# Gather buffer for the expert results moved into the finished attention buffers, with one slot per unit and a reworked gather loop

A Trainium2 kernel in raw Bass, reviewed for correctness before it was run.

## The reference

~~~python
import numpy as np
import jax
import jax.numpy as jnp
def _softmax(x, axis=-1):
    return jax.nn.softmax(x, axis=axis)
def _gelu(x):
    return jax.nn.gelu(x, approximate=True)
def _silu(x):
    return jax.nn.silu(x)
def _sigmoid(x):
    return jax.nn.sigmoid(x)
def _layernorm(x, axis=-1, eps=1e-05):
    m = jnp.mean(x, axis=axis, keepdims=True)
    v = jnp.var(x, axis=axis, keepdims=True)
    return (x - m) / jnp.sqrt(v + eps)
def _scatter_add(tgt, idx, src, axis=0):
    return tgt.at[idx].add(src)
def _segment_sum(src, seg, n):
    return jax.ops.segment_sum(src, seg, n)
kernel_name = 'mk_xattn_ffn_d1_seqx_r8_6a6c9f'
def setup_inputs(seed: int=0):
    np.random.seed(seed)
    _w = jnp.asarray
    def _rec_inputs():
        import jax
        import jax.numpy as jnp
        _rk = jax.random.key(seed)
        x = -0.0003929 + 0.9999 * jax.random.normal(jax.random.fold_in(_rk, 1), (16, 256, 128), jnp.float32)
        _lenS = 256 - jax.random.randint(jax.random.fold_in(_rk, 7), (16,), 0, max(1, 256 // 4) + 1, jnp.int32)
        _lenS2 = 1601 - jax.random.randint(jax.random.fold_in(_rk, 8), (16,), 0, max(1, 1601 // 4) + 1, jnp.int32)
        _ctx_1024P = jax.random.normal(jax.random.fold_in(_rk, 11), (16, 16, 128), jnp.float32)
        _ctx_1024c = jax.random.dirichlet(jax.random.fold_in(_rk, 511), 0.3 * jnp.ones((16,), jnp.float32), (16, 1601))
        _ctx_1024t = jnp.einsum('bsk,bkd->bsd', _ctx_1024c, _ctx_1024P)
        _ctx_1024t = _ctx_1024t * jax.lax.rsqrt(jnp.mean(jnp.square(_ctx_1024t)) + 1e-12) * 0.953939
        ctx_1024 = 2.81802e-05 + 1.00001 * (_ctx_1024t + 0.3 * jax.random.normal(jax.random.fold_in(_rk, 611), (16, 1601, 128), jnp.float32))
        _validS = jnp.arange(256)[None, :] < _lenS[:, None]
        _validS2 = jnp.arange(1601)[None, :] < _lenS2[:, None]
        _causal = jnp.tril(jnp.ones((256, 256), dtype=bool))
        mask_BxS2_ik0 = jnp.where(jnp.broadcast_to(_validS2[:, :], (16, 1601)), 0, 1).astype(jnp.int32)
        return (x, ctx_1024, mask_BxS2_ik0)
    x, ctx_1024, mask_BxS2_ik0 = _rec_inputs()
    def _L0_xattn_setup():
        import jax, jax.numpy as jnp
        import numpy as np
        D = 128
        NEG = -1000000000.0
        key = jax.random.key(seed)
        ks = jax.random.split(key, 9)
        B, Lq, Lk, d = (8, 256, 256, D)
        s = 1.0 / np.sqrt(d)
        return {'hm_tokens': jax.random.normal(ks[0], (B, Lq, d), jnp.float32), 'text_tokens': jax.random.normal(ks[1], (B, Lk, d), jnp.float32), 'text_mask': jax.random.randint(ks[2], (B, Lk), 0, 2, jnp.int32), 'Wq': jax.random.normal(ks[3], (d, d), jnp.float32) * s, 'bq': jnp.zeros((d,), jnp.float32), 'Wk': jax.random.normal(ks[4], (d, d), jnp.float32) * s, 'bk': jnp.zeros((d,), jnp.float32), 'Wv': jax.random.normal(ks[5], (d, d), jnp.float32) * s, 'bv': jnp.zeros((d,), jnp.float32)}
    _L0_xattn_all = _L0_xattn_setup()
    _L0_xattn_in = {k: v for k, v in _L0_xattn_all.items() if k in ('Wq', 'bq', 'Wk', 'bk', 'Wv', 'bv')}
    del _L0_xattn_all
    def _L0_ffn_setup():
        import jax, jax.numpy as jnp
        import numpy as np
        DIM = 128
        HIDDEN = 256
        N_EXPERTS = 8
        TOP_K = 2
        EPS = 1e-06
        def rms_norm(x, scale, eps=EPS):
            ms = jnp.mean(jnp.square(x.astype(jnp.float32)), axis=-1, keepdims=True)
            s = scale.astype(jnp.float32) * jax.lax.rsqrt(ms + eps)
            return x * s.astype(x.dtype)
        def moe_linear(xf, ids, W):
            E = W.shape[0]
            out = jnp.zeros((xf.shape[0], W.shape[1]), dtype=xf.dtype)
            for e in range(E):
                out = out + jnp.where((ids == e)[:, None], xf @ W[e].T, 0.0)
            return out
        key = jax.random.key(seed)
        k1, k2, k3, k4 = jax.random.split(key, 4)
        x = jax.random.normal(k1, (4, 512, DIM), dtype=jnp.float32)
        norm_scale = jnp.ones((DIM,), dtype=jnp.float32)
        w_router = jax.random.normal(k2, (N_EXPERTS, DIM), dtype=jnp.float32) / np.sqrt(DIM)
        lim_up = np.sqrt(6.0 / (DIM + 2 * HIDDEN))
        w_up = jax.random.uniform(k3, (N_EXPERTS, 2 * HIDDEN, DIM), dtype=jnp.float32, minval=-lim_up, maxval=lim_up)
        lim_dn = np.sqrt(6.0 / (HIDDEN + DIM))
        w_down = jax.random.uniform(k4, (N_EXPERTS, DIM, HIDDEN), dtype=jnp.float32, minval=-lim_dn, maxval=lim_dn)
        return {'x': x, 'norm_scale': norm_scale, 'w_router': w_router, 'w_up': w_up, 'w_down': w_down}
    _L0_ffn_all = _L0_ffn_setup()
    _L0_ffn_in = {k: v for k, v in _L0_ffn_all.items() if k in ('norm_scale', 'w_router', 'w_up', 'w_down')}
    del _L0_ffn_all
    return {'x': x, 'ctx_1024': ctx_1024, 'mask_BxS2_ik0': mask_BxS2_ik0, 'L0_xattn_Wq': _L0_xattn_in['Wq'], 'L0_xattn_bq': _L0_xattn_in['bq'], 'L0_xattn_Wk': _L0_xattn_in['Wk'], 'L0_xattn_bk': _L0_xattn_in['bk'], 'L0_xattn_Wv': _L0_xattn_in['Wv'], 'L0_xattn_bv': _L0_xattn_in['bv'], 'L0_ffn_norm_scale': _L0_ffn_in['norm_scale'], 'L0_ffn_w_router': _L0_ffn_in['w_router'], 'L0_ffn_w_up': _L0_ffn_in['w_up'], 'L0_ffn_w_down': _L0_ffn_in['w_down']}
def reference(x, ctx_1024, mask_BxS2_ik0, L0_xattn_Wq, L0_xattn_bq, L0_xattn_Wk, L0_xattn_bk, L0_xattn_Wv, L0_xattn_bv, L0_ffn_norm_scale, L0_ffn_w_router, L0_ffn_w_up, L0_ffn_w_down):
    import jax
    import jax.numpy as jnp
    def _L0_xattn_ref(hm_tokens, text_tokens, text_mask, Wq, bq, Wk, bk, Wv, bv):
        import jax, jax.numpy as jnp
        import numpy as np
        D = 128
        NEG = -1000000000.0
        d = hm_tokens.shape[-1]
        Q = hm_tokens @ Wq + bq
        K = text_tokens @ Wk + bk
        V = text_tokens @ Wv + bv
        scores = jnp.einsum('bqd,bkd->bqk', Q, K) / jnp.sqrt(jnp.float32(d))
        scores = jnp.where(text_mask[:, None, :] == 0, jnp.float32(NEG), scores)
        attn = jax.nn.softmax(scores, axis=-1)
        return jnp.einsum('bqk,bkd->bqd', attn, V)
    def _L0_ffn_ref(x, norm_scale, w_router, w_up, w_down):
        import jax, jax.numpy as jnp
        import numpy as np
        DIM = 128
        HIDDEN = 256
        N_EXPERTS = 8
        TOP_K = 2
        EPS = 1e-06
        def rms_norm(x, scale, eps=EPS):
            ms = jnp.mean(jnp.square(x.astype(jnp.float32)), axis=-1, keepdims=True)
            s = scale.astype(jnp.float32) * jax.lax.rsqrt(ms + eps)
            return x * s.astype(x.dtype)
        def moe_linear(xf, ids, W):
            E = W.shape[0]
            out = jnp.zeros((xf.shape[0], W.shape[1]), dtype=xf.dtype)
            for e in range(E):
                out = out + jnp.where((ids == e)[:, None], xf @ W[e].T, 0.0)
            return out
        B, S, D = x.shape
        skip = x
        xn = rms_norm(x, norm_scale)
        scores = (xn @ w_router.T).astype(jnp.float32)
        scores_topk, idx = jax.lax.top_k(scores, TOP_K)
        weights = jax.nn.softmax(scores_topk, axis=-1)
        xf = jnp.broadcast_to(xn[..., None, :], (B, S, TOP_K, D)).reshape(-1, D)
        ids = idx.reshape(-1)
        up = moe_linear(xf, ids, w_up)
        u, gate = jnp.split(up, 2, axis=-1)
        h = u * jax.nn.silu(gate)
        down = moe_linear(h, ids, w_down)
        down = down.reshape(B, S, TOP_K, D)
        out = jnp.sum(down * weights[..., None].astype(down.dtype), axis=-2)
        return out + skip
    x = x + _L0_xattn_ref(_layernorm(x, axis=-1), ctx_1024, mask_BxS2_ik0, L0_xattn_Wq, L0_xattn_bq, L0_xattn_Wk, L0_xattn_bk, L0_xattn_Wv, L0_xattn_bv)
    x = x + _L0_ffn_ref(_layernorm(x, axis=-1), L0_ffn_norm_scale, L0_ffn_w_router, L0_ffn_w_up, L0_ffn_w_down)
    return x
_drawn_inputs = setup_inputs
def setup_inputs(seed=0):
    import zlib
    import numpy as np
    out = dict(_drawn_inputs(seed))
    spreads = {'L0_xattn_bq': (0.0, 0.357),
     'L0_xattn_bk': (0.0, 0.8),
     'L0_xattn_bv': (0.0, 0.1),
     'L0_ffn_norm_scale': (1.0, 0.2)}
    factors = {}
    for name, (base, spread) in spreads.items():
        noise = np.random.default_rng([zlib.crc32(name.encode()), seed]).standard_normal(out[name].shape)
        drawn = base * np.exp(spread * noise) if base else spread * noise
        out[name] = jnp.asarray(drawn.astype(out[name].dtype))
    for name, factor in factors.items():
        out[name] = (out[name] * factor).astype(out[name].dtype)
    return out
~~~

## The kernel before

This version passed the check below.

Parts that the change does not touch are left out, as marked.

~~~python
from contextlib import ExitStack
import concourse.bass as bass
from concourse import mybir
F32 = mybir.dt.float32
I32 = mybir.dt.int32
U32 = mybir.dt.uint32
ALU = mybir.AluOpType
ACT = mybir.ActivationFunctionType
AX = mybir.AxisListType
P = 128
LN_EPS = 1e-5
RMS_EPS = 1e-6
MASKED = -1e30
LOWEST = -3.4e38
BANK = 512
def wait(eng, sem, value):
    if not isinstance(value, int) or value > 0:
        eng.wait_ge(sem, value)
def xattn_moe(nc, x, ctx_rows, ctx_cols, mask, wq, wk_t, wv, bq, bk, bv, norm_scale, w_router_t,
              w_up_t, w_down_t, out):
    B, SQ, D = x.shape
    SK = ctx_rows.shape[1]
    E, _, H2 = w_up_t.shape
    H = H2 // 2
    QT = SQ // P
    UNITS = B * QT
    TOK = B * SQ
    KT = -(-SK // P)
    TAIL = SK - (KT - 1) * P
    GROUPS = -(-KT // 4)
    HC = H // P
    SCALE = float(D) ** -0.5
    assert D == P and QT == 2 and B % 2 == 0 and B >= 6 and GROUPS == 4 and TAIL < P and HC == 2 and E == 8
    PAIRS = B // 2
    RING = 4
    TOP_K = 2
    GROUPS_D = 2
    GU = [UNITS * 5 // 8, UNITS * 3 // 8]
    GB = [TOP_K * n + E for n in GU]
    NB = sum(GB)
    FIRST_UNIT = [0, GU[0]]
    FIRST_BLOCK = [0, GB[0]]
    GOT = 12
    CH = 4
    SB = 2 * CH
    CHUNKS = [n // CH for n in GB]
    READY = GU[0] + 4
    SPLIT = READY // 4
    SCATTERS = 3
    assert NB % SB == 0 and GB[0] % CH == 0 and CHUNKS[0] % 2 == 0 and 1 < SPLIT < PAIRS
    def batch_part(t):
        return P if t < KT - 1 else TAIL
    x_tiles = x.rearrange("b (t p) d -> b p t d", p=P)
    out_tiles = out.rearrange("b (t p) d -> p (b t) d", p=P)
    rows_in = [nc.dram_tensor(f"rows_in{g}", [GB[g] * P, D], F32, kind="Internal").ap() for g in range(GROUPS_D)]
    rows_out = [nc.dram_tensor(f"rows_out{g}", [GB[g] * P, D], F32, kind="Internal").ap() for g in range(GROUPS_D)]
    mbias_dram = nc.dram_tensor("mbias_dram", [B, SK], F32, kind="Internal").ap()
    st = ExitStack()
    with st:
        def sb(name, shape, dt=F32):
            return st.enter_context(nc.sbuf_tensor(name, shape, dt))
        def sem(name):
            return st.enter_context(nc.semaphore(name))
        wq_sb = sb("wq_sb", [P, D])
        wkt_sb = sb("wkt_sb", [P, D])
        wv_sb = sb("wv_sb", [P, D])
        wr_sb = sb("wr_sb", [P, E])
        wup_sb = sb("wup_sb", [P, E, H2])
        wdn_sb = sb("wdn_sb", [P, E, HC, D])
        bq_col = sb("bq_col", [P, 1])
        bk_col = sb("bk_col", [P, 1])
        bv_rows = sb("bv_rows", [P, D])
        norm_rows = sb("norm_rows", [P, D])
        ident = sb("ident", [P, P])
        spare = sb("spare", [P, 8])
        minus_half = sb("minus_half", [P, QT])
        iota_i = sb("iota_i", [P, E], I32)
        iota_f = sb("iota_f", [P, E])
        x_in = sb("x_in", [P, 2, QT, D])
        xn1 = sb("xn1", [P, 2, QT, D])
        ctx_sb = sb("ctx_sb", [P, 2, KT, D])
        ctxt_sb = sb("ctxt_sb", [P, 2, SK])
        mask_i = sb("mask_i", [B, SK], I32)
        mbias_rows = sb("mbias_rows", [B, SK])
        mbias = sb("mbias", [P, 2, SK])
        xt_sb = sb("xt_sb", [P, SQ])
        qt_sb = sb("qt_sb", [P, SQ])
        gt_sb = sb("gt_sb", [P, 2, SQ])
        qbk = sb("qbk", [P, 2, QT])
        st1 = sb("st1", [P, QT, 6])
        mv1 = sb("mv1", [P, QT, 2])
        ve1 = sb("ve1", [P, QT])
        rstd1 = sb("rstd1", [P, QT])
        scores = sb("scores", [P, 2, SK])
        probs = sb("probs", [P, 2, SK])
        probs_t = sb("probs_t", [P, 2, KT * P])
        smax = sb("smax", [P, RING])
        smax2 = sb("smax2", [P, RING])
        ebias = sb("ebias", [P, RING])
        esum = sb("esum", [P, RING])
        rsum = sb("rsum", [P, RING])
        o_t = sb("o_t", [P, 2, P])
        x1 = sb("x1", [P, RING, D])
        st2 = sb("st2", [P, 6])
        mv2 = sb("mv2", [P, 2])
        ve2 = sb("ve2", [P, 1])
        ms = sb("ms", [P, 1])
        rstd2 = sb("rstd2", [P, 1])
        y = sb("y", [P, 2, D])
        ysq = sb("ysq", [P, D])
        ss = sb("ss", [P, 1])
        rrms = sb("rrms", [P, 1])
        xn2 = sb("xn2", [P, 2, D])
        xnt = sb("xnt", [P, 2, P])
        logits = sb("logits", [P, E])
        top = sb("top", [P, 8])
        top_i = sb("top_i", [P, 8], U32)
        top_f = sb("top_f", [P, 2, 2])
        sdiff = sb("sdiff", [P, 1])
        e2 = sb("e2", [P, 2, 1])
        den = sb("den", [P, 1])
        hot = sb("hot", [P, TOP_K, UNITS, E])
        gate_all = sb("gate_all", [P, UNITS, TOP_K])
        xn2_all = sb("xn2_all", [P, UNITS, D])
        base_all = sb("base_all", [P, UNITS, D])
        place = sb("place", [P, TOP_K, UNITS], I32)
        ones = sb("ones", [P, P])
        before = sb("before", [P, P])
        zeros = sb("zeros", [P, D])
        keep = [sb(f"keep{g}", [P, E, GU[g]]) for g in range(GROUPS_D)]
        count_i = sb("count_i", [P, GB[0]], I32)
        count_f = sb("count_f", [P, GB[0]])
        rows128 = sb("rows128", [P, GU[0]])
        rank = sb("rank", [P, GU[0] * E])
        total = sb("total", [P, E * GU[0]])
        upto = sb("upto", [P, E * GU[0]])
        filled = sb("filled", [P, E * GU[0]])
        blocks = sb("blocks", [P, E])
        blocks_end = sb("blocks_end", [P, E])
        first = sb("first", [P, E * GU[0]])
        spot = sb("spot", [P, GU[0] * E])
        spot_k = sb("spot_k", [P, TOP_K, GU[0] * E])
        place_f = sb("place_f", [P, TOP_K, GU[0]])
        past = sb("past", [P, GB[0], E])
        owner_f = sb("owner_f", [P, GB[0]])
        owner = sb("owner", [P, NB], I32)
        blk_x = sb("blk_x", [P, 2, CH, D])
        blk_xt = sb("blk_xt", [P, 2, P])
        th = sb("th", [P, 2, H])
        sg = sb("sg", [P, 2, H])
        hid = sb("hid", [P, 2, H])
        hid_t = sb("hid_t", [P, 2, HC * P])
        blk_y = sb("blk_y", [P, 2, CH, D])
        got = sb("got", [P, GOT, TOP_K, D])
        ps = st.enter_context(nc.psum_tensor("ps", [P, 8, BANK], F32))
        ps_scores = ps[:, 0:4, :].rearrange("p a b -> p (a b)")
        ps_turn = ps[:, 4:6, :]
        ps_o = ps[:, 6, :]
        ps_misc = ps[:, 7, :]
        s_consts = sem("consts_loaded")
        s_experts = sem("experts_loaded")
        s_mbias = [sem(f"mbias_loaded{j}") for j in range(2)]
        s_x = [sem(f"x_loaded{j}") for j in range(2)]
        s_ctx = [sem(f"ctx_loaded{j}") for j in range(2)]
        s_ctxt = [sem(f"ctxt_loaded{j}") for j in range(2)]
        s_mask = sem("mask_loaded")
        s_mrows = sem("mask_bias_made")
        s_mstore = sem("mask_bias_stored")
        s_stored = sem("stored")
        s_cleared = sem("rows_cleared")
        s_blk = [sem(f"block_rows_loaded{j}") for j in range(2)]
        s_ybuf = [sem(f"result_buffer_stored{j}") for j in range(2)]
        s_scat = [sem(f"rows_scattered{g}") for g in range(GROUPS_D)]
        s_got = [sem(f"rows_gathered{n}") for n in range(GOT)]
        s_pool = sem("pool_consts_set")
        s_ident = sem("ident_ready")
        s_xb = sem("x_plus_bv_ready")
        s_base = sem("base_ready")
        s_keep = sem("xn2_kept")
        s_zeros = sem("zeros_set")
        s_tables = sem("dispatch_tables_set")
        s_scores = sem("scores_ready")
        s_turned = sem("probs_turned")
        s_pv = sem("pv_done")
        s_attn = sem("attn_ready")
        s_xt = sem("xt_ready")
        s_qt = sem("qt_ready")
        s_gt = sem("gt_ready")
        s_rt = sem("rt_ready")
        s_logits = sem("logits_ready")
        s_rank = sem("rank_ready")
        s_bxt = sem("block_turned")
        s_up = sem("up_ready")
        s_ht = sem("hidden_turned")
        s_down = sem("down_ready")
        s_exp = sem("exp_done")
        s_pt_act = sem("probs_t_by_act")
        s_ot = sem("o_t_ready")
# ... lines 199 to 244 left out
        PLAN_STEPS = 13
        s_owner = sem("owners_ready")
        s_part = sem("first_choice_added")
        s_final = sem("result_ready")
        block = st.enter_context(nc.Block())
        def is_unit(u):
            return not isinstance(u, int) or 0 <= u < UNITS
        def is_block(m):
            return not isinstance(m, int) or 0 <= m < NB
        def run(eng, slot, first_group, before_steps, step, second_group):
            for k in range(4):
                slot(0, k)
            with eng.Fori(1, SPLIT) as i:
                for k in range(4):
                    slot(i, k)
            for n in range(4 * SPLIT, UNITS):
                if n == READY:
                    first_group()
# ... lines 263 to 281 left out
        def _(sp):
            def load(i, j, first=False):
# ... lines 284 to 292 left out
                sp.dma_start(mbias[:, j], mbias_dram[b].partition_broadcast(P)).then_inc(s_mbias[j], 16)
                wait(sp, s_pv, QT * (b - 1))
                sp.dma_start(ctx_sb[:, j, 0:KT - 1],
                             ctx_rows[b][0:(KT - 1) * P].rearrange("(t p) d -> p t d", p=P)).then_inc(s_ctx[j], 16)
                sp.dma_start(ctx_sb[0:TAIL, j, KT - 1], ctx_rows[b][(KT - 1) * P:SK]).then_inc(s_ctx[j], 16)
            sp.dma_start(mask_i[:], mask).then_inc(s_mask, 16)
            for dst, src in ((wq_sb[:], wq), (wkt_sb[:], wk_t), (bq_col[:], bq), (bk_col[:], bk)):
# ... lines 300 to 314 left out
            in_chunks = [t.rearrange("(c t p) d -> c p t d", t=CH, p=P) for t in rows_in]
            out_chunks = [t.rearrange("(c t p) d -> c p t d", t=CH, p=P) for t in rows_out]
            def load_chunk(c, i, j):
                g = 0 if c < CHUNKS[0] else 1
# ... lines 319 to 324 left out
            def chunk_pairs(i, n):
                with sp.Fori(i, n) as i2:
                    for j in range(2):
                        load_chunk(2 * i + 2, i2 + 1, j)
                        store_chunk(2 * i, i2, j)
            sp.wait_ge(s_scat[0], 16 * TOP_K * GU[0])
            for j in range(2):
                load_chunk(j, 0, j)
            LAST, END = CHUNKS[0] // 2, sum(CHUNKS) // 2
            chunk_pairs(0, LAST - 1)
            sp.wait_ge(s_scat[1], 16 * TOP_K * GU[1])
            for j in range(2):
                load_chunk(2 * LAST + j, LAST, j)
                store_chunk(2 * LAST - 2 + j, LAST - 1, j)
            chunk_pairs(LAST, END - 1)
            for j in range(2):
                store_chunk(2 * END - 2 + j, END - 1, j)
            for u in range(0, UNITS, 4):
                sp.wait_ge(s_final, u + 4)
                sp.dma_start(out_tiles[:, u:u + 4], base_all[:, u:u + 4]).then_inc(s_stored, 16)
            sp.wait_ge(s_stored, 16 * UNITS // 4)
        N_CONSTS = 8 * 16
        @block.gpsimd
        def _(pool):
# ... lines 349 to 360 left out
            def slot_first(i, k):
                u = 4 * i + k
                if is_unit(u - 2):
                    pool.wait_ge(s_y, u - 1)
                    pool.tensor_tensor(base_all[:, bass.ds(u - 2, 1)],
                                       x1[:, (k - 2) % 4:(k - 2) % 4 + 1], y[:, (k - 2) % 2:(k - 2) % 2 + 1],
                                       ALU.add).then_inc(s_base, 1)
# ... lines 368 to 382 left out
            def scatter(g, n):
                u, c = FIRST_UNIT[g] + n // TOP_K, n % TOP_K
                if n == 0:
                    pool.wait_ge(s_cleared, 16 * GROUPS_D)
                    pool.wait_ge(s_place, g + 1)
                    pool.wait_ge(s_keep, FIRST_UNIT[g] + GU[g])
                pool.indirect_dma_start(rows_in[g], bass.IndirectOffsetOnAxis(ap=place[:, c, u:u + 1], axis=0),
                                        xn2_all[:, u], None).then_inc(s_scat[g], 16)
            pool.memset(zeros[:], 0.0).then_inc(s_zeros, 1)
            pool.memset(ident[:], 0.0).then_inc(s_pool, 1)
# ... lines 393 to 399 left out
            rstd_of_x(0, 1)
            pool.memset(ones[:], 1.0).then_inc(s_tables, 1)
            for g in range(GROUPS_D):
                pool.memset(keep[g][:], 1.0).then_inc(s_tables, 1)
            pool.iota(count_i[:], pattern=[[1, GB[0]]], base=0, channel_multiplier=0).then_inc(s_tables, 1)
            pool.wait_ge(s_tables, 4)
            for g in range(GROUPS_D):
                pool.memset(keep[g][:, :, 0:1], 0.0).then_inc(s_tables, 1)
            pool.affine_select(out=before[:], in_=ones[:], compare_op=ALU.is_gt, fill=0.0, base=0,
                               pattern=[[1, P]], channel_multiplier=-1).then_inc(s_tables, 1)
            pool.tensor_copy(count_f[:], count_i[:]).then_inc(s_tables, 1)
            pool.wait_ge(s_tables, 8)
            pool.tensor_scalar(rows128[:], count_f[:, 0:GU[0]], float(P), None, ALU.mult).then_inc(s_tables, 1)
            pool.wait_ge(s_consts, N_CONSTS)
            make_xb(0, 0)
            for k in range(4):
                slot_first(0, k)
                slot_second(0, k)
            with pool.Fori(1, SPLIT) as i:
                for k in range(4):
                    slot_first(i, k)
                    slot_second(i, k)
            def scatters(sent):
                end = min(sent + SCATTERS, TOP_K * GU[0])
                for n in range(sent, end):
                    scatter(0, n)
                return end
            sent = 0
            for i in range(SPLIT, PAIRS + 1):
                for k in range(4):
                    slot_first(i, k)
                    if READY < 4 * i + k:
                        sent = scatters(sent)
                    slot_second(i, k)
                    if READY <= 4 * i + k:
                        sent = scatters(sent)
            assert sent == TOP_K * GU[0]
            for n in range(TOP_K * GU[1]):
                scatter(1, n)
            for u in range(UNITS):
                g = 0 if u < GU[0] else 1
                if u == FIRST_UNIT[g]:
                    for j in range(2):
                        pool.wait_ge(s_ybuf[j], 16 * sum(CHUNKS[:g + 1]) // 2)
                wait(pool, s_final, u - GOT + 1)
                for c in range(TOP_K):
                    pool.indirect_dma_start(got[:, u % GOT, c], None, rows_out[g],
                                            bass.IndirectOffsetOnAxis(ap=place[:, c, u:u + 1], axis=0)).then_inc(s_got[u % GOT], 16)
        @block.scalar
        def _(act):
            act.wait_ge(s_mrows, 1)
            act.dma_start(mbias_dram, mbias_rows[:]).then_inc(s_mstore, 16)
            act.wait_ge(s_consts, N_CONSTS)
            def prep_xt(i, j):
                b = 2 * i + j
                act.wait_ge(s_xt, b + 1)
                wait(act, s_qt, b)
                act.activation(xt_sb[:], ps_misc[:, 0:SQ], ACT.Copy).then_inc(s_xtc, 1)
            def prep_qt(i, j):
                b = 2 * i + j
                act.wait_ge(s_qt, b + 1)
                wait(act, s_gt, b)
                act.activation(qt_sb[:], ps_misc[:, 0:SQ], ACT.Identity, bias=bq_col[:]).then_inc(s_qtc, 1)
            def exp_unit(i, k):
                u = 4 * i + k
                act.wait_ge(s_ebias, u + 1)
                wait(act, s_turned, GROUPS * (u - 1))
                wait(act, s_rsum, u - 3)
                act.activation(probs[:, k % 2], scores[:, k % 2], ACT.Exp, bias=ebias[:, k:k + 1], scale=SCALE,
                               accum_out=esum[:, k:k + 1]).then_inc(s_exp, 1)
            def slot(i, k):
                u = 4 * i + k
                nxt = (i, k // 2 + 1) if k < 2 else (i + 1, 0)
                prep = k % 2 == 0 and is_unit(u + 2)
                if prep:
                    prep_xt(*nxt)
                if is_unit(u):
                    wait(act, s_pv, u - 1)
                    for g in range(GROUPS - 1):
                        if g == 2 and prep:
                            prep_qt(*nxt)
                        act.wait_ge(s_turned, GROUPS * u + g + 1)
                        act.activation(probs_t[:, k % 2, g * BANK:(g + 1) * BANK], ps_turn[:, g % 2],
                                       ACT.Copy).then_inc(s_pt_act, 1)
                if is_unit(u + 1):
                    exp_unit(*((i, k + 1) if k < 3 else (i + 1, 0)))
                if is_unit(u):
                    act.wait_ge(s_pv, u + 1)
                    wait(act, s_attn, u - 1)
                    act.activation(o_t[:, k % 2], ps_o[:, 0:P], ACT.Copy).then_inc(s_ot, 1)
                if is_unit(u - 3):
# ... lines 491 to 506 left out
            def step(i, k):
# ... lines 508 to 514 left out
                if is_block(m - 1):
                    act.wait_ge(s_ht, m)
                    wait(act, s_down, m - 2)
                    act.activation(hid_t[:, (k - 1) % 2], ps[:, 4 + (k - 1) % 2, 0:HC * P], ACT.Copy).then_inc(s_htc, 1)
            run(act, slot, lambda: None, lambda: block_xt(0, 0), step, [])
        @block.vector
        def _(dve):
# ... lines 522 to 534 left out
            def ln1_var(i, j):
                dve.wait_ge(s_mv1, 2 * i + j + 1)
                dve.tensor_scalar(ve1[:], mv1[:, :, 1], LN_EPS, None, ALU.add).then_inc(s_ve1, 1)
            def ln1_norm(i, j):
                b = 2 * i + j
                dve.wait_ge(s_rs1, b + 1)
                wait(dve, s_xt, b - 1)
                for t in range(QT):
                    last = dve.tensor_scalar(xn1[:, j, t], x_in[:, j, t], mv1[:, t, 0:1], rstd1[:, t:t + 1],
                                             ALU.subtract, ALU.mult)
                last.then_inc(s_xn1, 1)
            def prep_gt(i, j):
# ... lines 547 to 552 left out
            def maximum(i, k):
# ... lines 554 to 556 left out
                dve.wait_ge(s_mbias[j], 16 * (i + 1))
                wait(dve, s_exp, u - 1)
                take_waits(1)
                dve.tensor_tensor_reduce(out=scores[:, k % 2], in0=ps_scores[:, 0:SK], in1=mbias[:, j], scale=1.0,
                                         scalar=LOWEST, op0=ALU.add, op1=ALU.max,
                                         accum_out=smax[:, k:k + 1]).then_inc(s_max, 1)
            def bias_sum(i, k):
# ... lines 564 to 567 left out
                dve.tensor_scalar(smax2[:, k:k + 1], smax[:, k:k + 1], qbk[:, j, k % 2:k % 2 + 1], -SCALE, ALU.add,
                                  ALU.mult).then_inc(s_max2, 1)
            def bias(i, k):
                u = 4 * i + k
                dve.wait_ge(s_max2, u + 1)
                dve.scalar_tensor_tensor(ebias[:, k:k + 1], qbk[:, k // 2, k % 2:k % 2 + 1], SCALE, smax2[:, k:k + 1],
                                         ALU.mult, ALU.add).then_inc(s_ebias, 1)
            def post_sum(i, kk):
                u = 4 * i + kk
                r = kk % RING
                dve.wait_ge(s_exp, u + 1)
                dve.reciprocal(rsum[:, r:r + 1], esum[:, r:r + 1]).then_inc(s_rsum, 1)
            def post(i, kk):
# ... lines 581 to 584 left out
                dve.wait_ge(s_xb, (2 * i + kk // 2 + 1))
                dve.scalar_tensor_tensor(x1[:, r], ps_o[:, 0:D], rsum[:, r:r + 1], x1[:, r], ALU.mult,
                                         ALU.add).then_inc(s_x1, 1)
            def ln2_stats(i, kk):
# ... lines 589 to 595 left out
            def ln2_var(i, kk):
                dve.wait_ge(s_mv2, 4 * i + kk + 1)
                dve.tensor_scalar(ve2[:], mv2[:, 1:2], LN_EPS, None, ALU.add).then_inc(s_ve2, 1)
            def ln2_norm(i, kk):
                u = 4 * i + kk
                dve.wait_ge(s_rs2, u + 1)
                wait(dve, s_base, u - 1)
                dve.tensor_scalar(y[:, kk % 2], x1[:, kk % RING], mv2[:, 0:1], rstd2[:], ALU.subtract,
                                  ALU.mult).then_inc(s_y, 1)
            def rms_sum(i, kk):
                u = 4 * i + kk
                dve.wait_ge(s_y, u + 1)
                dve.tensor_tensor_reduce(out=ysq[:], in0=y[:, kk % 2], in1=y[:, kk % 2], scale=1.0, scalar=0.0,
                                         op0=ALU.mult, op1=ALU.add, accum_out=ss[:]).then_inc(s_ss, 1)
            def rms_mean(i, kk):
                dve.wait_ge(s_ss, 4 * i + kk + 1)
                dve.tensor_scalar(ms[:], ss[:], 1.0 / D, RMS_EPS, ALU.mult, ALU.add).then_inc(s_ms, 1)
            def rms_norm(i, kk):
                u = 4 * i + kk
                dve.wait_ge(s_rr, u + 1)
                wait(dve, s_rt, u - 1)
                wait(dve, s_keep, u - 1)
                dve.scalar_tensor_tensor(xn2[:, kk % 2], y[:, kk % 2], rrms[:], norm_rows[:], ALU.mult,
                                         ALU.mult).then_inc(s_xn2, 1)
            def take_logits(i, kk):
                u = 4 * i + kk
                dve.wait_ge(s_logits, u + 1)
                dve.tensor_copy(logits[:], ps_misc[:, 0:E]).then_inc(s_lg, 1)
            def best(i, kk):
                dve.wait_ge(s_lg, 4 * i + kk + 1)
                take_waits(3)
                dve.max(top[:], logits[:]).then_inc(s_top, 1)
            def best_index(i, kk):
                dve.wait_ge(s_top, 4 * i + kk + 1)
# ... lines 630 to 637 left out
            def unit_gates(i, kk):
                return gate_all[:, bass.ds(4 * i + kk, 1)].rearrange("p a c -> p (a c)")
            def gates_sum(i, kk):
                dve.wait_ge(s_e2, 4 * i + kk + 1)
                dve.tensor_scalar(den[:], e2[:, kk % 2], 1.0, None, ALU.add).then_inc(s_den, 1)
            def gates_hot(i, kk):
                u = 4 * i + kk
                dve.wait_ge(s_topf, u + 1)
                for c in range(TOP_K):
                    dve.tensor_scalar(hot[:, c, bass.ds(u, 1)].rearrange("p a e -> p (a e)"), iota_f[:],
                                      top_f[:, kk % 2, c:c + 1], None, ALU.is_equal)
            def gates_first(i, kk):
                dve.wait_ge(s_den, 4 * i + kk + 1)
                dve.reciprocal(unit_gates(i, kk)[:, 0:1], den[:]).then_inc(s_w1, 1)
            def gates_second(i, kk):
                dve.wait_ge(s_w1, 4 * i + kk + 1)
                w = unit_gates(i, kk)
                dve.tensor_tensor(w[:, 1:2], w[:, 0:1], e2[:, kk % 2], ALU.mult).then_inc(s_gates, 1)
            def last_probs_t(i, k):
                u = 4 * i + k
                dve.wait_ge(s_turned, GROUPS * (u + 1))
                wait(dve, s_pv, u - 1)
                dve.tensor_copy(probs_t[0:TAIL, k % 2, (KT - 1) * P:KT * P],
                                ps_turn[0:TAIL, (GROUPS - 1) % 2, 0:P]).then_inc(s_pt_dve, 1)
            def slot(i, k):
                u = 4 * i + k
# ... lines 664 to 722 left out
            dve.wait_ge(s_mask, 16)
            dve.tensor_scalar(mbias_rows[:], mask_i[:], 0, MASKED, ALU.is_equal, ALU.mult).then_inc(s_mrows, 1)
            dve.wait_ge(s_iota, 1)
            def ln1(i, j):
# ... lines 727 to 748 left out
            def plan_ranks(g):
# ... lines 750 to 753 left out
                then(dve.tensor_tensor_scan(flat(upto, g), keep[g][:].rearrange("p e u -> p (e u)"), flat(total, g), 0.0,
                                            ALU.mult, ALU.add))
            def plan_blocks(g):
                shape = [P, E, GU[g]]
                then(dve.tensor_tensor(by_expert(filled, g), by_expert(upto, g)[:, :, GU[g] - 1:GU[g]].broadcast_to(shape),
                                       rows128[:, 0:GU[g]].unsqueeze(1).broadcast_to(shape), ALU.is_gt))
                then(dve.tensor_reduce(blocks[:], by_expert(filled, g), AX.X, ALU.add))
                then(dve.tensor_tensor_scan(blocks_end[:], ones[:, 0:E], blocks[:], 0.0, ALU.mult, ALU.add))
                then(dve.tensor_tensor(blocks[:], blocks_end[:], blocks[:], ALU.subtract))
            def plan_owners(g):
                then(dve.tensor_tensor(past[:, 0:GB[g]], blocks_end[:].unsqueeze(1).broadcast_to([P, GB[g], E]),
                                       count_f[:, 0:GB[g]].unsqueeze(2).broadcast_to([P, GB[g], E]), ALU.is_le))
                then(dve.tensor_reduce(owner_f[:, 0:GB[g]], past[:, 0:GB[g]], AX.X, ALU.add))
                dve.tensor_scalar(owner[:, FIRST_BLOCK[g]:FIRST_BLOCK[g] + GB[g]], owner_f[:, 0:GB[g]], E - 1.0, None,
                                  ALU.min).then_inc(s_owner, 1)
            def plan_places(g):
                us = slice(FIRST_UNIT[g], FIRST_UNIT[g] + GU[g])
                then(dve.tensor_tensor(flat(first, g), flat(upto, g), flat(total, g), ALU.subtract))
                then(dve.scalar_tensor_tensor(by_expert(first, g), blocks[:].unsqueeze(2).broadcast_to([P, E, GU[g]]), float(P),
                                              by_expert(first, g), ALU.mult, ALU.add))
                then(dve.tensor_tensor(by_unit(spot, g), by_unit(rank, g), by_expert(first, g).rearrange("p e u -> p u e"),
                                       ALU.add))
                for c in range(TOP_K):
                    last = dve.tensor_tensor(by_unit(spot_k[:, c], g), hot[:, c, us], by_unit(spot, g), ALU.mult)
                then(last)
                for c in range(TOP_K):
                    last = dve.tensor_reduce(place_f[:, c, 0:GU[g]], by_unit(spot_k[:, c], g), AX.X, ALU.add)
                then(last)
                dve.tensor_copy(place[:, :, us], place_f[:, :, 0:GU[g]]).then_inc(s_place, 1)
            plan = [plan_ranks, plan_blocks, plan_places, plan_owners]
            def first_group():
                dve.wait_ge(s_tables, 9)
                for part in plan:
                    part(0)
            def step(i, k):
                m = SB * i + k
                if is_block(m):
                    dve.wait_ge(s_th, m + 1)
                    dve.scalar_tensor_tensor(sg[:, k % 2], th[:, k % 2], 1.0, ps[:, 2 + k % 2, H:H2], ALU.add,
                                             ALU.mult).then_inc(s_sg, 1)
                    dve.wait_ge(s_sg, m + 1)
                    wait(dve, s_ht, m - 1)
                    dve.scalar_tensor_tensor(hid[:, k % 2], sg[:, k % 2], 0.5, ps[:, 2 + k % 2, 0:H], ALU.mult,
                                             ALU.mult).then_inc(s_h, 1)
                if is_block(m - 2):
                    i2, k2 = shift(i, k, -2, SB)
                    dve.wait_ge(s_down, m - 1)
                    if k2 % CH == 0:
                        wait(dve, s_ybuf[k2 // CH], 16 * i2)
                    dve.tensor_copy(blk_y[:, k2 // CH, k2 % CH], ps[:, (6, 1)[k % 2], 0:D]).then_inc(s_y2, 1)
            run(dve, slot, first_group, lambda: None, step, plan)
            assert planned[0] == GROUPS_D * PLAN_STEPS
            dve.wait_ge(s_base, UNITS)
            for u in range(UNITS):
                n = u % GOT
                dve.wait_ge(s_got[n], 16 * TOP_K * (u // GOT + 1))
                dve.scalar_tensor_tensor(base_all[:, u], got[:, n, 0], gate_all[:, u, 0:1], base_all[:, u], ALU.mult,
                                         ALU.add).then_inc(s_part, 1)
                dve.wait_ge(s_part, u + 1)
                dve.scalar_tensor_tensor(base_all[:, u], got[:, n, 1], gate_all[:, u, 1:2], base_all[:, u], ALU.mult,
                                         ALU.add).then_inc(s_final, 1)
        @block.tensor
        def _(pe):
            pe.wait_ge(s_consts, N_CONSTS)
            pe.wait_ge(s_ident, 1)
            def prep_xt(i, j, routed):
                b = 2 * i + j
                pe.wait_ge(s_xn1, b + 1)
                wait(pe, s_lg, routed)
                wait(pe, s_qbk, b)
                for t in range(QT):
                    last = pe.transpose(ps_misc[:, t * P:(t + 1) * P], xn1[:, j, t], ident[:])
                last.then_inc(s_xt, 1)
            def prep_qt(i, j):
                b = 2 * i + j
                pe.wait_ge(s_xtc, b + 1)
                pe.matmul(ps_misc[:, 0:SQ], wq_sb[:], xt_sb[:], start=True, stop=True).then_inc(s_qt, 1)
            def prep_gt(i, j):
                b = 2 * i + j
                pe.wait_ge(s_qtc, b + 1)
                pe.matmul(ps_misc[:, 0:SQ], wkt_sb[:], qt_sb[:], start=True, stop=True)
                for t in range(QT):
                    last = pe.matmul(ps_misc[:, SQ + t:SQ + t + 1], qt_sb[:, t * P:(t + 1) * P], bk_col[:],
                                     start=True, stop=True)
                last.then_inc(s_gt, 1)
            def score(i, k):
                u = 4 * i + k
                j = k // 2
                pe.wait_ge(s_gtc, 2 * i + j + 1)
                pe.wait_ge(s_ctxt[j], 16 * (i + 1))
                wait(pe, s_max, u)
                for c in range(0, SK, BANK):
                    n = min(BANK, SK - c)
                    last = pe.matmul(ps_scores[:, c:c + n], gt_sb[:, j, (k % 2) * P:(k % 2 + 1) * P],
                                     ctxt_sb[:, j, c:c + n], start=True, stop=True)
                last.then_inc(s_scores, 1)
            def turn(i, k, g):
                u = 4 * i + k
                if g == 0:
                    pe.wait_ge(s_exp, u + 1)
                if g < 2:
                    wait(pe, *((s_pt_act, 3 * u) if g == 0 else (s_pt_dve, u)))
                else:
                    pe.wait_ge(s_pt_act, 3 * u + g - 1)
                for t in range(4 * g, min(4 * g + 4, KT)):
                    n = batch_part(t)
                    last = pe.transpose(ps_turn[0:n, g % 2, (t - 4 * g) * P:(t - 4 * g + 1) * P],
                                        probs[:, k % 2, t * P:t * P + n], ident[:])
                last.then_inc(s_turned, 1)
            def times_ctx(i, k, g):
                u = 4 * i + k
                j = k // 2
                if g == 0:
                    pe.wait_ge(s_ctx[j], 32 * (i + 1))
                    wait(pe, s_x1, u)
                if g < GROUPS - 1:
                    pe.wait_ge(s_pt_act, 3 * u + g + 1)
                else:
                    pe.wait_ge(s_pt_dve, u + 1)
                for t in range(4 * g, min(4 * g + 4, KT)):
                    n = batch_part(t)
                    last = pe.matmul(ps_o[:, 0:P], ctx_sb[0:n, j, t], probs_t[0:n, k % 2, t * P:(t + 1) * P],
                                     start=t == 0, stop=t == KT - 1)
                if g == GROUPS - 1:
                    last.then_inc(s_pv, 1)
            def slot(i, k):
                u = 4 * i + k
# ... lines 881 to 917 left out
            def rank_rows(g):
                units = FIRST_UNIT[g] + GU[g]
                pe.wait_ge(s_gates, units)
                pe.wait_ge(s_lg, min(units + 1, UNITS))
                pe.wait_ge(s_rtc, min(units + 2, UNITS))
                for n, table in enumerate((before, ones)):
                    for c in range(TOP_K):
                        rows = hot[:, c, FIRST_UNIT[g]:units].rearrange("p u e -> p (u e)")
                        last = pe.matmul(ps_misc[:, n * GU[g] * E:(n + 1) * GU[g] * E], table[:], rows, start=c == 0,
                                         stop=c == TOP_K - 1)
                last.then_inc(s_rank, 1)
                pe.wait_ge(s_plan, g * PLAN_STEPS + 1)
# ... lines 930 to 970 left out
            def before_steps():
                pe.wait_ge(s_experts, 32)
                pe.wait_ge(s_max, UNITS)
                pe.wait_ge(s_pt_dve, UNITS)
                pe.wait_ge(s_pt_act, 3 * UNITS)
                pe.wait_ge(s_owner, 1)
                load_owner(0, 0)
                turn_block(0, 0)
            run(pe, slot, lambda: rank_rows(0), before_steps, step, [rank_rows, lambda g: None, lambda g: None, second_owners])
def kernel(x, ctx_1024, mask_BxS2_ik0, L0_xattn_Wq, L0_xattn_bq, L0_xattn_Wk, L0_xattn_bk, L0_xattn_Wv,
           L0_xattn_bv, L0_ffn_norm_scale, L0_ffn_w_router, L0_ffn_w_up, L0_ffn_w_down):
# ... lines 982 to 1003 left out
    aps = [nc.dram_tensor(n, a.shape, mybir.dt.from_np(a.dtype), kind="ExternalInput").ap() for n, a in arrays.items()]
    out = nc.dram_tensor("out", arrays["x"].shape, F32, kind="ExternalOutput").ap()
# ... lines 1006 to 1009 left out
~~~

## The change

The gathered expert rows get a slot for every unit instead of a ring of 12, so the Pool queue can issue all gathers of a group without waiting for the vector engine to consume earlier ones. The space comes from `scores`, `probs` and `probs_t`, which are dead once attention is over; all three and `got` become views of one `attention` tensor. Before the first gather, Pool waits for the last exp, the last transpose of the probabilities and the last product with the context. The completion semaphores grow from 12 to 16 and are indexed by `u % GOT`.

~~~diff
--- before.py
+++ after.py
@@ -39,9 +39,9 @@
     GB = [TOP_K * n + E for n in GU]
     NB = sum(GB)
     FIRST_UNIT = [0, GU[0]]
     FIRST_BLOCK = [0, GB[0]]
-    GOT = 12
+    GOT = 16
     CH = 4
     SB = 2 * CH
     CHUNKS = [n // CH for n in GB]
     READY = GU[0] + 4
@@ -90,11 +90,12 @@
         st1 = sb("st1", [P, QT, 6])
         mv1 = sb("mv1", [P, QT, 2])
         ve1 = sb("ve1", [P, QT])
         rstd1 = sb("rstd1", [P, QT])
-        scores = sb("scores", [P, 2, SK])
-        probs = sb("probs", [P, 2, SK])
-        probs_t = sb("probs_t", [P, 2, KT * P])
+        attention = sb("attention", [P, max(2 * (2 * SK + KT * P), UNITS * TOP_K * D)])
+        scores = attention[:, 0:2 * SK].rearrange("p (a n) -> p a n", a=2)
+        probs = attention[:, 2 * SK:4 * SK].rearrange("p (a n) -> p a n", a=2)
+        probs_t = attention[:, 4 * SK:4 * SK + 2 * KT * P].rearrange("p (a n) -> p a n", a=2)
         smax = sb("smax", [P, RING])
         smax2 = sb("smax2", [P, RING])
         ebias = sb("ebias", [P, RING])
         esum = sb("esum", [P, RING])
@@ -150,9 +151,9 @@
         sg = sb("sg", [P, 2, H])
         hid = sb("hid", [P, 2, H])
         hid_t = sb("hid_t", [P, 2, HC * P])
         blk_y = sb("blk_y", [P, 2, CH, D])
-        got = sb("got", [P, GOT, TOP_K, D])
+        got = attention[:, 0:UNITS * TOP_K * D].rearrange("p (u c d) -> p u c d", u=UNITS, c=TOP_K)
         ps = st.enter_context(nc.psum_tensor("ps", [P, 8, BANK], F32))
         ps_scores = ps[:, 0:4, :].rearrange("p a b -> p (a b)")
         ps_turn = ps[:, 4:6, :]
         ps_o = ps[:, 6, :]
@@ -440,11 +441,14 @@
                 g = 0 if u < GU[0] else 1
                 if u == FIRST_UNIT[g]:
                     for j in range(2):
                         pool.wait_ge(s_ybuf[j], 16 * sum(CHUNKS[:g + 1]) // 2)
-                wait(pool, s_final, u - GOT + 1)
+                if u == 0:
+                    pool.wait_ge(s_exp, UNITS)
+                    pool.wait_ge(s_turned, GROUPS * UNITS)
+                    pool.wait_ge(s_pv, UNITS)
                 for c in range(TOP_K):
-                    pool.indirect_dma_start(got[:, u % GOT, c], None, rows_out[g],
+                    pool.indirect_dma_start(got[:, u, c], None, rows_out[g],
                                             bass.IndirectOffsetOnAxis(ap=place[:, c, u:u + 1], axis=0)).then_inc(s_got[u % GOT], 16)
         @block.scalar
         def _(act):
             act.wait_ge(s_mrows, 1)
@@ -804,14 +808,13 @@
             run(dve, slot, first_group, lambda: None, step, plan)
             assert planned[0] == GROUPS_D * PLAN_STEPS
             dve.wait_ge(s_base, UNITS)
             for u in range(UNITS):
-                n = u % GOT
-                dve.wait_ge(s_got[n], 16 * TOP_K * (u // GOT + 1))
-                dve.scalar_tensor_tensor(base_all[:, u], got[:, n, 0], gate_all[:, u, 0:1], base_all[:, u], ALU.mult,
+                dve.wait_ge(s_got[u % GOT], 16 * TOP_K * (u // GOT + 1))
+                dve.scalar_tensor_tensor(base_all[:, u], got[:, u, 0], gate_all[:, u, 0:1], base_all[:, u], ALU.mult,
                                          ALU.add).then_inc(s_part, 1)
                 dve.wait_ge(s_part, u + 1)
-                dve.scalar_tensor_tensor(base_all[:, u], got[:, n, 1], gate_all[:, u, 1:2], base_all[:, u], ALU.mult,
+                dve.scalar_tensor_tensor(base_all[:, u], got[:, u, 1], gate_all[:, u, 1:2], base_all[:, u], ALU.mult,
                                          ALU.add).then_inc(s_final, 1)
         @block.tensor
         def _(pe):
             pe.wait_ge(s_consts, N_CONSTS)
~~~

## The check

The check is the build for the chip, then a run in the instruction-level simulator with its race detector on. The run must end, and the outputs must be finite and agree with the reference within bounds. The ways it can end:

A. it passes
B. a data race: two accesses to the same memory (SBUF, PSUM or DRAM) that nothing orders, a PSUM bank conflict among them
C. a semaphore race: a wait that different increments can meet, or an increment or clear that is not ordered with a wait and can change what the wait sees
D. deadlock or hang: instructions wait on each other for ever, whether the build finds the cycle, the simulator stops, or the run times out
E. NaN or inf turns up in an output or on the way
F. wrong values: finite, but they differ from the reference by more than the check allows
G. a read of memory that was never written or still holds another tile's data, or an access out of bounds
H. the build refuses the kernel: no space, an operand or instruction that the hardware rules do not allow, or a check of the builder such as low-precision accumulation
I. the chip stops the program with an error

## The review, before the run

**Sizes.** B=16, QT=2, so UNITS=32. SK=1601, KT=13, GU=[20, 12], GB=[48, 32], CHUNKS=[12, 8]. `attention` holds max(2·(3202+1664), 32·2·128) = max(9732, 8192) = 9732 floats, about 38 KiB per partition. That is less than the old four tensors together. `got` covers columns 0 to 8191: all of `scores` (0–3201), all of `probs` (3202–6403) and part of `probs_t` (6404–9731).

**Views.** Indexing a rearranged view has precedent in `ps_scores[:, c:c + n]`. `got[:, u, c]` is a contiguous [P, D] piece. fp32 keeps every start element-aligned. Safe.

**Aliasing of `attention`.**
- `scores` is written by DVE and read by ACT's exp. `pool.wait_ge(s_exp, UNITS)` covers the reads. It also covers the writes, through `s_max`, `s_max2` and `s_ebias`, which lead to that exp.
- `probs` is written by exp and read by the PE transposes. `pool.wait_ge(s_turned, GROUPS * UNITS)` is 128, four increments per unit. Safe.
- `probs_t` is written by ACT and DVE, each awaited by PE through `s_pt_act` and `s_pt_dve`, and read by `times_ctx`. `pool.wait_ge(s_pv, UNITS)` covers it.
- The waits are made once at u=0, and Pool order carries them to later gathers. No data race over the reused space.

**DRAM side.** The `s_ybuf` waits are unchanged: 96 per buffer for group 0 and 160 for group 1. Successive stores from one `blk_y` half are chained by the DVE wait on `s_ybuf`, so those counts are unambiguous. `place` is unchanged.

**Slots.** Each unit owns its `got` columns, so dropping `wait(pool, s_final, u - GOT + 1)` cannot overwrite unread data.

**Semaphores of the gathers: the least trusted place.** There are 32 units but 16 semaphores. Unit u and unit u+16 both use `then_inc(s_got[u % GOT], 16)`, and DVE waits for `16 * TOP_K * (u // GOT + 1)`, which is 32 and then 64.

The removed `s_final` wait did two jobs. It protected the ring slot. It also kept unit u+GOT's increments behind DVE's wait for unit u, because `s_final` reaches u+1 only after that wait.

Now Pool issues units 0 to 19 with no wait between them. Take `s_got[0]`. The two gathers of unit 0 and the two of unit 16 can all be in flight, worth 64 in total. DVE's wait for 32 can be met by one gather of unit 0 plus one of unit 16, or by any mix of per-engine increments.

The overlap is real. Group 0's gathers start once the first 12 chunks are stored, while DVE still has group 1's blocks to process. DVE can therefore reach `wait_ge(s_got[0], 32)` with the count already past 32.

Units 20 to 31 share with 4 to 15. The only wait before unit 20 is on `s_ybuf`, which says nothing of DVE having passed `s_got[4]`.

Being on one Pool queue does not help. The Trainium skill's "DMA: Bandwidth & Descriptors" says that the engines of a DMA finish independently, and that two DMAs in flight on one semaphore can satisfy a wait before the earlier one has landed. The rest of the kernel respects this: `s_scat` has one semaphore per group, and the load semaphores are reused only after consumption.

In a simulated run the older gathers probably finish first, so the values would be right. A detector that asks which increments can meet a wait should object. It might instead report an unordered read of `got`. If it treats the Pool queue as ordered, the version passes.

**Hang.** Waits only became weaker, and the three new ones are on totals that are reached. Increments per semaphore total 64, the highest wait.

**Never-written reads, numerics.** Every `got` row read is fully gathered first in normal order. The arithmetic is unchanged.

**Build.** Four more semaphores and less SBUF; no new instruction kind.

Chances: A 22%, B 9%, C 63%, D 1%, E 1%, F 1%, G 1%, H 2%, I 0%.

Forecast: C

## The result

The version failed with a semaphore race.

~~~text
SemaphoreRace: DVE (I-3173) waits for semaphore $121 rows_gathered0 >= 32, which can be met by Pool (I-769) (incremented it to 16), Pool (I-772) (incremented it to 32) and also by Pool (I-865) (incremented it to 48), Pool (I-868) (incremented it to 64): on hardware the wait may pass after either.
~~~

## The repair

A later version passed the same check. Against the failing version:

~~~diff
--- before.py
+++ after.py
@@ -34,19 +34,19 @@
     PAIRS = B // 2
     RING = 4
     TOP_K = 2
     GROUPS_D = 2
     GU = [UNITS * 5 // 8, UNITS * 3 // 8]
     GB = [TOP_K * n + E for n in GU]
     NB = sum(GB)
     FIRST_UNIT = [0, GU[0]]
     FIRST_BLOCK = [0, GB[0]]
-    GOT = 16
+    GOT = 2
     CH = 4
     SB = 2 * CH
     CHUNKS = [n // CH for n in GB]
     READY = GU[0] + 4
     SPLIT = READY // 4
     SCATTERS = 3
     assert NB % SB == 0 and GB[0] % CH == 0 and CHUNKS[0] % 2 == 0 and 1 < SPLIT < PAIRS
     def batch_part(t):
         return P if t < KT - 1 else TAIL
@@ -166,19 +166,19 @@
         s_ctxt = [sem(f"ctxt_loaded{j}") for j in range(2)]
         s_mask = sem("mask_loaded")
         s_mrows = sem("mask_bias_made")
         s_mstore = sem("mask_bias_stored")
         s_stored = sem("stored")
         s_cleared = sem("rows_cleared")
         s_blk = [sem(f"block_rows_loaded{j}") for j in range(2)]
         s_ybuf = [sem(f"result_buffer_stored{j}") for j in range(2)]
         s_scat = [sem(f"rows_scattered{g}") for g in range(GROUPS_D)]
-        s_got = [sem(f"rows_gathered{n}") for n in range(GOT)]
+        s_got = [sem(f"rows_gathered{n}") for n in range(UNITS // GOT)]
         s_pool = sem("pool_consts_set")
         s_ident = sem("ident_ready")
         s_xb = sem("x_plus_bv_ready")
         s_base = sem("base_ready")
         s_keep = sem("xn2_kept")
         s_zeros = sem("zeros_set")
         s_tables = sem("dispatch_tables_set")
         s_scores = sem("scores_ready")
         s_turned = sem("probs_turned")
@@ -442,19 +442,19 @@
                 if u == FIRST_UNIT[g]:
                     for j in range(2):
                         pool.wait_ge(s_ybuf[j], 16 * sum(CHUNKS[:g + 1]) // 2)
                 if u == 0:
                     pool.wait_ge(s_exp, UNITS)
                     pool.wait_ge(s_turned, GROUPS * UNITS)
                     pool.wait_ge(s_pv, UNITS)
                 for c in range(TOP_K):
                     pool.indirect_dma_start(got[:, u, c], None, rows_out[g],
-                                            bass.IndirectOffsetOnAxis(ap=place[:, c, u:u + 1], axis=0)).then_inc(s_got[u % GOT], 16)
+                                            bass.IndirectOffsetOnAxis(ap=place[:, c, u:u + 1], axis=0)).then_inc(s_got[u // GOT], 16)
         @block.scalar
         def _(act):
             act.wait_ge(s_mrows, 1)
             act.dma_start(mbias_dram, mbias_rows[:]).then_inc(s_mstore, 16)
             act.wait_ge(s_consts, N_CONSTS)
             def prep_xt(i, j):
                 b = 2 * i + j
                 act.wait_ge(s_xt, b + 1)
                 wait(act, s_qt, b)
@@ -803,19 +803,19 @@
                     i2, k2 = shift(i, k, -2, SB)
                     dve.wait_ge(s_down, m - 1)
                     if k2 % CH == 0:
                         wait(dve, s_ybuf[k2 // CH], 16 * i2)
                     dve.tensor_copy(blk_y[:, k2 // CH, k2 % CH], ps[:, (6, 1)[k % 2], 0:D]).then_inc(s_y2, 1)
             run(dve, slot, first_group, lambda: None, step, plan)
             assert planned[0] == GROUPS_D * PLAN_STEPS
             dve.wait_ge(s_base, UNITS)
             for u in range(UNITS):
-                dve.wait_ge(s_got[u % GOT], 16 * TOP_K * (u // GOT + 1))
+                dve.wait_ge(s_got[u // GOT], 16 * TOP_K * GOT)
                 dve.scalar_tensor_tensor(base_all[:, u], got[:, u, 0], gate_all[:, u, 0:1], base_all[:, u], ALU.mult,
                                          ALU.add).then_inc(s_part, 1)
                 dve.wait_ge(s_part, u + 1)
                 dve.scalar_tensor_tensor(base_all[:, u], got[:, u, 1], gate_all[:, u, 1:2], base_all[:, u], ALU.mult,
                                          ALU.add).then_inc(s_final, 1)
         @block.tensor
         def _(pe):
             pe.wait_ge(s_consts, N_CONSTS)
             pe.wait_ge(s_ident, 1)
~~~

## Which parts matter

Each of these was run through the same check:

- the repair without its part at lines 43 to 43 (from `GOT = 16`) of the failing version: passed the check
- only the part of the repair at lines 175 to 175 (from `s_got = [sem(f"rows_gathered{n}") for n in range(GOT)]`) of the failing version: was refused by the build ("IndexError: list index out of range /   line 1009, in kernel: xattn_moe(nc, *aps, out) /   line 348, in xattn_moe: @block.gpsimd")
- only the part of the repair at lines 812 to 812 (from `dve.wait_ge(s_got[u % GOT], 16 * TOP_K * (u // GOT + 1))`) of the failing version: deadlocked ("DeadlockException: Deadlock detected! / simulate(): machine quiescent with 17 timeline(s) still parked — deadlock: /   core 0 I-275: parked on SemWait { wait: SyncWait { sync_type: semaphore, id: 209, ant_name: Some("result_ready"), wait_mode: sem_ge_imm, wait_value: Some(4), wait_reg: None }, receive_overhead_ns: 0 }")
- the repair without its part at lines 175 to 175 (from `s_got = [sem(f"rows_gathered{n}") for n in range(GOT)]`) of the failing version: was refused by the build ("IndexError: list index out of range /   line 1009, in kernel: xattn_moe(nc, *aps, out) /   line 348, in xattn_moe: @block.gpsimd")
- only the part of the repair at lines 43 to 43 (from `GOT = 16`) of the failing version: failed with a semaphore race, as before
- only the part of the repair at lines 451 to 451 (from `bass.IndirectOffsetOnAxis(ap=place[:, c, u:u + 1], axis=0)).then_inc(s`) of the failing version: failed with a semaphore race, as before

## Why

**The cause.** Two pieces of the failing version do not fit together. `then_inc(s_got[u % GOT], 16)` with `GOT = 16` and 32 units puts two units on every semaphore. The diff also removed `wait(pool, s_final, u - GOT + 1)`, the only thing that kept the second unit's gathers behind the vector engine's wait for the first.

**The arithmetic.** `s_got[0]` (`rows_gathered0`) is incremented only for u = 0 and u = 16, by `TOP_K` = 2 gathers each, 16 per gather. In Pool order the count goes 16, 32, 48, 64. These are the four increments in the message: I-769 and I-772 belong to unit 0, I-865 and I-868 to unit 16.

DVE's first wait in its final loop is `16 * TOP_K * (u // GOT + 1)` = 32. From unit 0 to unit 16 Pool waits for nothing that depends on DVE having passed that wait. `s_ybuf` for group 0, `s_exp`, `s_turned` and `s_pv` are all waited for at u = 0. All four gathers can therefore be in flight when DVE waits, and the 32 can be made up partly of unit 16's increments.

In the version before, unit u + 12 waited for `s_final` to reach u + 1, which DVE signals only after its wait for unit u. The old wait guarded the ring slot and also gave the semaphore count its meaning. Giving each unit its own slot made only the first job unnecessary.

By the same code, units 1 to 15 share with units 17 to 31. The tool printed only the first case. The second waits, for 64, are for the full total and are sound.

**The repair.** It indexes by `u // GOT` and waits for `16 * TOP_K * GOT`. With `GOT = 2` there are 16 semaphores, each used by two neighbouring units, and every wait is for 64, all that the semaphore ever receives. No other increment can meet the wait, so this is a cure and does not merely silence the check.

**What the runs of parts decide.**
- Line 43 (`GOT = 2`) is not needed. Without it there are two semaphores and each wait is for 16·2·16 = 512, again the full total, and the check passed. The value sets how many units share a semaphore, and so how many units DVE waits for at once. Alone it still races.
- Line 451 alone still races. All of units 0 to 15 then increment `s_got[0]`, while DVE still waits for 32.
- Line 812 alone deadlocks. In code order, DVE's wait on `s_got[0]` stands before the first increment of `s_final`, and SP's `sp.wait_ge(s_final, u + 4)` stands at the first output store. DVE waits for 512 on a semaphore that gets 64, and SP, parked on `result_ready` at 4, waits for DVE. The report shows a wait on `result_ready` for 4, which by the printed code is SP's; DVE's is inferred from the arithmetic.
- Line 175 sizes the list. Alone, it gives 2 semaphores while `u % GOT` runs to 15. Left out with `GOT = 2`, it also gives 2 while `u // GOT` runs to 15. Both are the `IndexError`.

The cure is thus lines 451 and 812 together, with a list long enough. Those two alone, keeping `GOT = 16` and its 16 semaphores, should be enough: not run. The repair without 451 and the repair without 812 were not run either.

The `attention` views and the three waits at u = 0 are unchanged by the repair and passed with it, so they are no part of the fault.

## On a chip

It could do harm. The Trainium skill's "DMA: Bandwidth & Descriptors" says that a DMA's engines finish independently and reports stale data read on trn2 when two DMAs in flight shared one semaphore. Here DVE could then add rows of `got` that have not fully landed, finite wrong values with no error; no chip run of this kernel is shown, so how often is open.

## The review in hindsight

The review was right in letter and place. The deciding step was to ask what the removed wait had done besides protecting the slot: "It also kept unit u+GOT's increments behind DVE's wait for unit u". It then counted one semaphore through: "The two gathers of unit 0 and the two of unit 16 can all be in flight, worth 64 in total", against a wait for 32. The tool's message names the same semaphore, wait value and four increments.

It also checked that the overlap is reachable, by noting that group 0's gathers may start while DVE still has group 1's blocks, and that the `s_ybuf` wait before unit 20 does not order DVE's gather waits. The aliasing of `attention` was cleared with the three waits; the repaired version kept that code and passed.

The 22% left on a pass rested on the detector treating the Pool queue as ordered. The skill page it cited already says that completion cannot be taken from queue order. No other flaw stands out.

## What to carry to other kernels

When a change gives every item its own buffer slot and drops the wait that guarded slot reuse, check whether that wait also kept later increments of a shared semaphore away from an earlier wait. For each DMA semaphore, list every increment that can have been issued by the time of a wait, and check that the wait's value needs all of them except those that waits chain behind the counted ones, so that no later increment can stand in for an earlier one. The repair meets this by grouping neighbouring DMAs on a semaphore that no other DMA uses and waiting for the group's total, while a modulo index with rising wait values needs an ordering between the rounds. Change the index of the increments, the index of the wait and its value together, as the runs of single parts raced, deadlocked or failed to build.
